# A change to a kernel

A Trainium2 kernel in Tile. Each change is traced through the code before it is run; then its result is given, and at the end why.

## The inputs

From the reference program:

~~~python
kernel_name = 'mk_conv_seq_d1_conv_nchw512_3e84c6'
def setup_inputs(seed: int = 0):
    np.random.seed(seed)
    _w = jnp.asarray
    def _rec_inputs():
        import jax
        import jax.numpy as jnp
        _gk = jax.random.key(seed)
        x = -0.0001732 + 1 * jax.random.normal(jax.random.fold_in(_gk, 1), (4, 512, 48, 48), jnp.float32)
        return x
    x = _rec_inputs()
    def _L0_conv_setup():
        import math
        import jax, jax.numpy as jnp
        import numpy as np
        EPS = 1e-05
        NUM_GROUPS = 32
        def _group_norm(x, scale, bias):
            b, c, h, w = x.shape
            xr = x.reshape(b, NUM_GROUPS, c // NUM_GROUPS, h, w)
            mean = xr.mean(axis=(2, 3, 4), keepdims=True)
            var = xr.var(axis=(2, 3, 4), keepdims=True)
            xn = ((xr - mean) * jax.lax.rsqrt(var + EPS)).reshape(b, c, h, w)
            return xn * scale[None, :, None, None] + bias[None, :, None, None]
        key = jax.random.key(seed)
        ks = jax.random.split(key, 4)
        B, C, H, W = (4, 512, 48, 48)
        return {'x': jax.random.normal(ks[0], (B, C, H, W), dtype=jnp.float32), 'gn_scale': jnp.ones((C,), dtype=jnp.float32), 'gn_bias': jnp.zeros((C,), dtype=jnp.float32), 'qkv_w': jax.random.normal(ks[1], (3 * C, C), dtype=jnp.float32) * (1.0 / math.sqrt(C)), 'qkv_b': jnp.zeros((3 * C,), dtype=jnp.float32), 'proj_w': jax.random.normal(ks[2], (C, C), dtype=jnp.float32) * (1.0 / math.sqrt(C)), 'proj_b': jnp.zeros((C,), dtype=jnp.float32), 'num_heads': 8}
    _L0_conv_all = _L0_conv_setup()
    _L0_conv_in = {k: v for k, v in _L0_conv_all.items() if k in ('gn_scale', 'gn_bias', 'qkv_w', 'qkv_b', 'proj_w', 'proj_b', )}
    del _L0_conv_all
    return {
        "x": x,
        "L0_conv_gn_scale": _L0_conv_in["gn_scale"],
        "L0_conv_gn_bias": _L0_conv_in["gn_bias"],
        "L0_conv_qkv_w": _L0_conv_in["qkv_w"],
        "L0_conv_qkv_b": _L0_conv_in["qkv_b"],
        "L0_conv_proj_w": _L0_conv_in["proj_w"],
        "L0_conv_proj_b": _L0_conv_in["proj_b"],
    }
~~~

## The kernel

This version passes the check below. Parts that the changes do not touch are left out, as marked.

~~~python
import math
from collections import deque
from contextlib import ExitStack
import numpy as np
import concourse.bass as bass
import concourse.tile as tile
from concourse import mybir
from concourse._compat import with_exitstack
from concourse.masks import make_identity
F32 = mybir.dt.float32
F32R = mybir.dt.float32r
F16 = mybir.dt.float16
# ... lines 13 to 18 left out
B, C, T = 4, 512, 48 * 48
HEADS, D = 8, 64
GROUP = C // 32
EPS = 1e-5
P = 128
NC = C // P
NPAIR = HEADS // 2
NG = B * NPAIR
NT = T // P
SCALE = float(np.float16(1.0 / math.sqrt(math.sqrt(D))))
BURST = 3
BEHIND = 2
# ... lines 31 to 34 left out
QB = 512
QBLOCKS = [(o, min(QB, T - o)) for o in range(0, T, QB)]
NQ = len(QBLOCKS)
# ... lines 38 to 50 left out
):
    nc = tc.nc
    const = ctx.enter_context(tc.tile_pool(name="const", bufs=1))
# ... lines 54 to 57 left out
    work = ctx.enter_context(tc.tile_pool(name="work", bufs=2))
    ps_s = ctx.enter_context(tc.tile_pool(name="ps_s", bufs=2, space=PSUM))
# ... lines 60 to 62 left out
    def load_x(b):
        chunks = []
        for c in range(NC):
# ... lines 66 to 69 left out
            chunks.append(t)
# ... lines 71 to 92 left out
    for sign, base in ((1, 0), (-1, GROUP - 1)):
        nc.gpsimd.affine_select(
# ... lines 95 to 97 left out
            fill=0.0,
# ... lines 99 to 106 left out
    nc.vector.tensor_scalar(bqk, bqkv[:, : 2 * NC], SCALE, None, ALU.mult)
    kq = []
    for s in range(2):
# ... lines 110 to 119 left out
        kq.append((ke, ko, qe, qo, vv))
    sums = []
    for s in range(2):
        t = const.tile([P, GTB], F32, name=f"sums{s}")
        nc.vector.memset(t, 1.0)
        sums.append(t)
    gab = {}
    def norm_items(b):
# ... lines 128 to 134 left out
        def finish():
# ... lines 136 to 142 left out
            nc.vector.tensor_tensor(dev2, dev, dev, ALU.mult)
            var = work.tile([P, NC], F32, tag="gvar", name=f"var_{b}")
            nc.vector.tensor_tensor(var, mv[:, :, 1], dev2, ALU.add)
# ... lines 146 to 148 left out
            nc.vector.tensor_scalar(veps, pv, EPS, None, ALU.add)
# ... lines 150 to 152 left out
            nc.vector.tensor_tensor(ga, rstd, gsc, ALU.mult)
            mga = work.tile([P, NC], F32, tag="mga", name=f"mga_{b}")
            nc.vector.tensor_tensor(mga, mean, ga, ALU.mult)
# ... lines 156 to 158 left out
        for c in range(NC):
            items.append((1.5, lambda c=c: chunk(c)))
        items.append((0.5, finish))
        return items
    def pair_items(g):
        b, pr = divmod(g, NPAIR)
# ... lines 165 to 167 left out
        def load_hn(key, j):
            t = blkp.tile([P, NC, GTB], F32, tag="blk", name=f"hn_{g}_{key}")
            ga, gb = gab[b]
            for c in range(NC):
                nc.gpsimd.tensor_scalar(
# ... lines 173 to 176 left out
                    ALU.mult,
                    ALU.add,
# ... lines 179 to 191 left out
        def project(part, key, name, done):
            for c in range(NC):
                def one(c=c):
                    mm(part, key, c, name)
                    if c == NC - 1:
                        done(pw[name])
                items.append((0.64, one))
        def put_qk(part, j, even, odd):
            def done(ps):
                col = part * NPAIR + pr
                for lo, t in ((0, even), (D, odd)):
                    nc.scalar.activation(
                        t[lo : lo + D, bass.ts(j, GTB)],
                        ps[lo : lo + D, :],
                        AF.Identity,
                        bias=bqk[lo : lo + D, col : col + 1],
                        scale=SCALE,
                    )
            return done
        def put_v(j):
            def done(ps):
                vt = work.tile([P, GTB], F16, tag="vt", name=f"vt_{g}_{j}")
                col = 2 * NPAIR + pr
                nc.scalar.activation(vt, ps, AF.Identity, bias=bqkv[:, col : col + 1])
                pt = ps_w.tile([P, GTPB, 2, D], F16, tag="pw", name=f"vtr_{g}_{j}")
                for i in range(GTPB):
                    nc.tensor.transpose(
                        pt[:, i, :, :].rearrange("p h d -> p (h d)"),
                        vt[:, bass.ts(i, P)],
                        ident,
                    )
                nc.vector.tensor_copy(vv[:, bass.ts(j, GTPB), :, 0:D], pt)
            return done
        def max_tile(j, i, s, mx):
            t0 = (j * GTPB + i) * P
            for h, (q, k) in enumerate(((qe, ke), (qo, ko))):
# ... lines 228 to 237 left out
        def put_max(j, mx):
# ... lines 239 to 244 left out
            for h, (lo, q) in enumerate(((D, qe), (0, qo))):
# ... lines 246 to 254 left out
        for j in range(GNB):
            items.append((0.0, lambda j=j: load_hn(("k", j), j)))
            project(1, ("k", j), f"k{j}", put_qk(1, j, ke, ko))
        for j in range(GNB):
            items.append((0.0, lambda j=j: load_hn(("qv", j), j)))
            project(0, ("qv", j), f"q{j}", put_qk(0, j, qe, qo))
            project(2, ("qv", j), f"v{j}", put_v(j))
# ... lines 262 to 264 left out
            items.append((0.0, new_mx))
            for i in range(GTPB):
                for s in range(GNB):
                    items.append(
                        (0.35, lambda j=j, i=i, s=s, mx=mx: max_tile(j, i, s, mx[0]))
                    )
            items.append((0.3, lambda j=j, mx=mx: put_max(j, mx[0])))
            items.append(("block", j))
        return items
    atts = {}
    def proj_items(b, j):
        cols = bass.ts(j, GTB)
        at, pw = {}, {}
        def load():
            at[0] = blkp.tile([P, NC, GTB], F32, tag="blk", name=f"a32_{b}_{j}")
            for c in range(NC):
                nc.gpsimd.tensor_copy(at[0][:, c, :], atts[b * NPAIR + c][:, cols])
        def one(o, c):
# ... lines 283 to 291 left out
            if c == NC - 1:
                xt = xs[b][o][:, cols]
                nc.vector.scalar_tensor_tensor(
                    xt, pw[o], bproj[:, o : o + 1], xt, ALU.add, ALU.add
# ... lines 296 to 298 left out
        for o in range(NC):
            for c in range(NC):
                items.append((0.64, lambda o=o, c=c: one(o, c)))
        return items
    def attend(g, items):
# ... lines 304 to 308 left out
        total = sum(w for w, _ in items) or 1.0
        done, nxt = 0.0, 0
# ... lines 311 to 314 left out
            ps = ps_s.tile([P, 2, 512], F32, tag="ps", name=f"ps_{g}_{k}")
# ... lines 316 to 325 left out
        def values(k):
# ... lines 327 to 350 left out
            for jj in (j - 1, j):
# ... lines 352 to 355 left out
                nc.gpsimd.tensor_tensor(
                    att[:, bass.ts(jj, GTB)], avs[jj], ib, ALU.mult
                )
        n = len(steps)
        for k in range(n + LAG):
# ... lines 361 to 363 left out
            while nxt < len(items) and done <= share:
                w, run = items[nxt]
                run()
                done += w
# ... lines 368 to 370 left out
        while nxt < len(items):
            items[nxt][1]()
            nxt += 1
    def merged(items, at_block):
        found = []
        for it in items:
            if it[0] == "block":
                found += at_block(it[1])
            else:
                found.append(it)
        return found
    nothing = lambda j: []
    for _, run in norm_items(0) + merged(pair_items(0), nothing):
        run()
    last = B * NPAIR - 1
    for g in range(last + 1):
        b, pr = divmod(g, NPAIR)
# ... lines 388 to 399 left out
        for _, run in proj_items(B - 1, j):
# ... lines 401 to 414 left out
):
    nc = tc.nc
    RES = NC
    const = ctx.enter_context(tc.tile_pool(name="const", bufs=1))
    xpool = ctx.enter_context(tc.tile_pool(name="xpool", bufs=1))
    qkp = ctx.enter_context(tc.tile_pool(name="qkp", bufs=3))
    vpool = ctx.enter_context(tc.tile_pool(name="vpool", bufs=1))
    apool = ctx.enter_context(tc.tile_pool(name="apool", bufs=1))
    ppool = ctx.enter_context(tc.tile_pool(name="ppool", bufs=3))
    work = ctx.enter_context(tc.tile_pool(name="work", bufs=2))
    small = ctx.enter_context(tc.tile_pool(name="small", bufs=2))
    dram = ctx.enter_context(tc.tile_pool(name="dram", bufs=4, space=DRAM))
    ps_s = ctx.enter_context(tc.tile_pool(name="ps_s", bufs=3, space=PSUM))
# ... lines 428 to 430 left out
    SPARE = {(1, 2): lambda c: ("res", RES), (1, 3): lambda c: (f"a32_{c}", 1)}
    def load_x(b, j, c, engine):
        o, n = QBLOCKS[j]
        name = f"x_{b}_{c}_{j}"
        if (b, j) in SPARE:
            tag, bufs = SPARE[b, j](c)
# ... lines 437 to 458 left out
    for c in range(NC):
        for j in range(NQ):
# ... lines 461 to 478 left out
        wproj[c] = work.tile([P, C], F32, tag="res", bufs=RES, name=f"wproj_{c}")
# ... lines 480 to 494 left out
    bq = const.tile([P, NC], F32, name="bq")
    bkq = const.tile([P, NC], F32, name="bkq")
    nc.gpsimd.tensor_scalar(bq, bqkv[:, :NC], SCALE, None, ALU.mult)
    nc.gpsimd.tensor_scalar(bkq, bqkv[:, NC : 2 * NC], SCALE, None, ALU.mult)
    nc.gpsimd.tensor_tensor(bkq, bkq, bq, ALU.subtract)
# ... lines 500 to 502 left out
            return ps_s.tile([P, 2, QB], F32, tag="ps", name=name)[:, 0, :]
# ... lines 504 to 508 left out
    ALL = range(NC)
# ... lines 510 to 513 left out
    def stats(b, j, c):
        if b not in stat:
            stat[b] = small.tile([P, NC, NQ, 6], F32, tag="st", bufs=1, name=f"st_{b}")
        nc.vector.bn_stats(stat[b][:, c, j, :], hn[b, c, j])
    def aggregate(b, chunks=ALL):
# ... lines 519 to 524 left out
    def group_scale(b, chunks=ALL):
# ... lines 526 to 533 left out
        nc.vector.tensor_scalar(veps, grouped[:, :, 1], EPS, None, ALU.add)
        rstd = small_tile(NGROUP, "rstd")
        nc.gpsimd.tensor_tensor(rstd, veps, mhalf, ALU.pow)
        both = small_tile(SQ * 2, "both").rearrange("p (s c) -> p s c", s=2)
        spread = both.rearrange("p s (g j) -> p s g j", g=NGROUP)
        nc.vector.tensor_copy(
            spread[:, 0], grouped[:, :, 0:1].to_broadcast((P, NGROUP, GROUP))
        )
        coef[b, chunks[0]] = both, spread, rstd
    def coefficients(b, chunks=ALL):
        both, spread, rstd = coef.pop((b, chunks[0]))
        nc.vector.tensor_copy(
            spread[:, 1], rstd.unsqueeze(2).to_broadcast((P, NGROUP, GROUP))
        )
        cols = small_tile(SQ * 2, "cols").rearrange("p (s c) -> p s c", s=2)
        nc.vector.transpose(cols, both)
        cs = slice(chunks[0], chunks[-1] + 1)
        ga, mga, gb = (
            small.tile([P, NC], F32, tag=f"{n}{chunks[0] % 2}", name=f"{n}_{b}")[:, cs]
            for n in ("ga", "mga", "gb")
        )
        nc.vector.tensor_tensor(ga, cols[:, 1, cs], gsc[:, cs], ALU.mult)
        nc.vector.tensor_tensor(mga, cols[:, 0, cs], ga, ALU.mult)
        nc.vector.tensor_tensor(gb, gbi[:, cs], mga, ALU.subtract)
        for i, c in enumerate(chunks):
            ab[b, c] = ga[:, i : i + 1], gb[:, i : i + 1]
    def norm(b, j, c):
        t = hn[b, c, j]
        ga, gb = ab[b, c]
        nc.vector.tensor_scalar(t, t, ga, gb, ALU.mult, ALU.add)
    def norm_chunk(b, c):
        ga, gb = ab[b, c]
        for j in range(NQ):
            t = hn[b, c, j]
            nc.scalar.activation(t, t, AF.Identity, bias=gb, scale=ga)
    def piece(us, run, first=False, last=False, when=None):
        return [us, run, first, last, when, 0, NG]
    def chain_pieces(us, one, steps):
        def run(chunks):
            for c in chunks:
                one(c)
        return [
            piece(us * len(chunks), lambda chunks=chunks: run(chunks), i == 0, last)
            for i, chunks in enumerate(steps)
            for last in (i == len(steps) - 1,)
# ... lines 579 to 585 stand in the diff
        pw = {0: bank}
        def one(c):
            if g not in qk:
                qk[g] = [
                    qkp.tile([P, T], F16, tag=a, name=f"{a}_{g}") for a in ("q", "k")
                ]
            if c == 0 and bank is None:
                pw[0] = chain_bank(f"pqk_{g}_{part}_{j}")
            w0 = part * C + pr * P
            for lo in (0, D):
                nc.tensor.matmul(
                    pw[0][lo : lo + D, :n],
                    wqkv[:, c, w0 + lo : w0 + lo + D],
                    hn[b, c, j],
                    start=(c == 0),
                    stop=(c == NC - 1),
                )
            def evacuate():
                col = part * NPAIR + pr
                nc.vector.tensor_scalar(
                    qk[g][part][:, o : o + n],
                    pw[0][:, :n],
                    bqkv[:, col : col + 1],
                    SCALE,
                    ALU.add,
                    ALU.mult,
                )
            if bank is not None:
                return evacuate
            if c == NC - 1:
                evacuate()
        return one
    def qk_chain(g, part, j):
        n = QBLOCKS[j][1]
        steps = qk_steps(g, part, j)
        return chain_pieces(n / 600.0, steps, HALVES if n == QB else WHOLE)
    HALF = QB // 2
    wino = []
    parts, weights, sent = {}, {}, {}
    pool_work = deque()
    def x_of(g, j, upper, second):
        b = g // NPAIR
        return [
            hn[b, 2 * upper + c, j][:, second * HALF : (second + 1) * HALF]
            for c in range(2)
        ]
    def w_of(g, part, upper):
        w0 = part * C + g % NPAIR * P
        return wqkv[:, 2 * upper : 2 * upper + 2, w0 : w0 + P]
    def weight_sums(g):
        a11, a12, a21, a22 = (w_of(g, part, up) for part in (0, 1) for up in (0, 1))
        s = [
            work.tile([P, 2, P], F32, tag=f"s{i}", bufs=1, name=f"s{i}_{g}")
            for i in range(4)
        ]
        nc.gpsimd.tensor_tensor(s[0], a21, a22, ALU.add)
        nc.gpsimd.tensor_tensor(s[2], a11, a21, ALU.subtract)
        nc.gpsimd.tensor_tensor(s[1], s[0], a11, ALU.subtract)
        nc.gpsimd.tensor_tensor(s[3], a12, s[1], ALU.subtract)
        weights[g] = s
    def x_sums(k, which):
        g, j = wino[k]
        b11, b12, b21, b22 = (x_of(g, j, up, sec) for up in (0, 1) for sec in (0, 1))
        if which == 4:
            t = parts[k, 2]
            ins = b21, [t[:, 0], t[:, 1]]
        else:
            t = work.tile([P, 2, HALF], F32, tag=f"t{which}", name=f"t{which}_{g}_{j}")
            if which == 1:
                ins = b12, b11
            elif which == 3:
                ins = b22, b12
            else:
                ins = b22, [parts[k, 1][:, 0], parts[k, 1][:, 1]]
        for c in range(2):
            nc.gpsimd.tensor_tensor(t[:, c], ins[0][c], ins[1][c], ALU.subtract)
        parts[k, which] = t
    def free(k, which):
# ... lines 664 to 669 stand in the diff
        return b == 0 or all((b, j, c) in normed for c in ALL)
    def prepare(upto, count):
        while pool_work and count > 0:
            k, which = pool_work[0]
            if k > upto or not there(k) or not free(k, which):
                return
            pool_work.popleft()
            if which == 0:
                weight_sums(wino[k][0])
            else:
                x_sums(k, which)
            count -= 1
    def ready_for(k, which):
        while pool_work and pool_work[0] <= (k, 9) and (k, which) not in parts:
            assert there(pool_work[0][0]) and free(*pool_work[0])
            prepare(k, 1)
    def temp(n, tag, name):
        return work.tile([P, n], F32, tag=tag, bufs=1, name=name)
    def product(to, w, xs):
        for c in range(2):
            for lo in (0, D):
                nc.tensor.matmul(
                    to[lo : lo + D, :],
                    w[:, c, lo : lo + D],
                    xs[c],
                    start=(c == 0),
                    stop=(c == 1),
                )
    def halves_of(t):
        return [t[:, 0], t[:, 1]]
    def wino_pieces(g, js):
        b, pr = divmod(g, NPAIR)
        first = len(wino)
        for j in js:
            k = len(wino)
            if not wino or wino[-1][0] != g:
                pool_work.append((k, 0))
            wino.append((g, j))
            pool_work.extend((k, which) for which in (1, 3, 2))
        col = slice(pr, pr + 1)
        u3 = {}
        def two_banks(name):
            bank = chain_bank(name)
            return bank[:, :HALF], bank[:, HALF:]
        def scaled(engine, to, ps, other):
            engine.scalar_tensor_tensor(to, ps, SCALE, other, ALU.mult, ALU.add)
        def one(i, j):
            if g not in qk:
                qk[g] = [
                    qkp.tile([P, T], F16, tag=a, name=f"{a}_{g}") for a in ("q", "k")
                ]
            p1, p2 = two_banks(f"p12_{g}_{j}")
            product(p1, w_of(g, 0, 0), x_of(g, j, 0, 0))
# ... lines 723 to 729 stand in the diff
            ready_for(k, 2)
            p6, p7 = two_banks(f"p67_{g}_{j}")
            product(p6, weights[g][1], halves_of(parts[k, 2]))
            product(p7, weights[g][2], halves_of(parts[k, 3]))
            sent[k, 2] = True
            x_sums(k, 4)
            u2 = parts[k, "u2"] = temp(HALF, "u2q", f"u2q_{g}_{j}")
            scaled(nc.vector, u2, p6, parts[k, "t1"])
# ... lines 738 to 760 stand in the diff
                product(p4, w_of(g, 1, 1), halves_of(parts[first + i, 4]))
                sent[first + i, 4] = True
            o = QBLOCKS[js[0]][0]
            to = qk[g][1][:, o : o + 2 * QB].rearrange("p (a t) -> p a t", a=2)
            scaled(
                nc.vector,
                to[:, :, :HALF],
                last_bank[0].rearrange("p (a t) -> p a t", a=2),
                u3[0].rearrange("p (a t) -> p a t", a=2),
            )
        us = QB / 300.0
        found = []
# ... lines 773 to 778 stand in the diff
    def small_pieces(g, j):
        n = QBLOCKS[j][1]
        bank, evacuate = {}, []
        def one_part(part):
            if part == 0:
                bank[0] = chain_bank(f"pqk_{g}_{j}")
            one = qk_steps(g, part, j, bank[0][:, part * n : (part + 1) * n])
            for c in ALL:
                done = one(c)
            evacuate.append(done)
            if part == 1:
                for done in evacuate:
# ... lines 791 to 797 stand in the diff
    def group_pieces(g, js):
        return wino_pieces(g, js) if len(js) == 2 else small_pieces(g, *js)
    vv = {}
    def v_chain(b, half, i):
        cols = bass.ts(half, C // 2)
        pw = {}
        def one(a):
            if a == 0:
                if i == 0:
                    vv[b, half] = vpool.tile(
                        [P, NT, C // 2], F16, tag=f"v{half}", name=f"v{half}_{b}"
                    )
                pw[0] = chain_bank(f"pv_{b}_{half}_{i}").rearrange(
                    "p (a n) -> p a n", a=2
                )
            at = (i + a) * P % QB
            for c in range(NC):
                for lo in (0, D):
                    nc.tensor.matmul(
                        pw[0][lo : lo + D, a, :],
                        hn[b, c, i * P // QB][:, at + lo : at + lo + D],
                        wqkv[:, c, 2 * C + half * C // 2 :][:, : C // 2],
                        start=(c == 0),
                        stop=(c == NC - 1),
                    )
            if a == 1:
                nc.vector.tensor_tensor(
                    vv[b, half][:, i : i + 2, :],
                    pw[0],
                    bv[:, cols].unsqueeze(1).to_broadcast((P, 2, C // 2)),
# ... lines 828 to 834 stand in the diff
    fetches, order = [], deque()
    proj_list = [
        (j, range(m, m + QB // n))
        for j, (_, n) in enumerate(QBLOCKS)
        for m in range(0, NC, QB // n)
    ]
    def rows_of(dram_tensor, b, j, chunks):
        o, n = QBLOCKS[j]
        found = dram_tensor[b, chunks[0] * P : (chunks[-1] + 1) * P, o : o + n]
        return found.rearrange("(m p) n -> p m n", p=P)
    def residual(b, j, chunks):
        n = QBLOCKS[j][1]
        if in_two(b, j):
            tag = f"x{chunks[0]}_{(j - NQ + 2) % 3}"
            xt = xpool.tile([P, QB], F32, tag=tag, name=f"r_{b}_{j}_{chunks[0]}")
        else:
            xt = work.tile(
                [P, QB], F32, tag="res", bufs=RES, name=f"r_{b}_{j}_{chunks[0]}"
            )
        xt = xt.rearrange("p (m n) -> p m n", n=n)
        nc.sync.dma_start(xt, rows_of(x, b, j, chunks))
        res[b, j, chunks[0]] = xt
    def in_two(b, j):
        return b == B - 1 and j >= NQ - 3
    def left_over(b, j):
        return b == B - 1 and j >= NQ - 2
    def att32(b, j, pairs=range(NC)):
        o, n = QBLOCKS[j]
        for c in pairs:
            if left_over(b, j):
                t = xpool.tile([P, n], F32R, tag=f"x{c}_{j}", name=f"a32_{b}_{j}_{c}")
            else:
                t = work.tile(
                    [P, QB], F32R, tag=f"a32_{c}", bufs=1, name=f"a32_{b}_{j}_{c}"
                )
            at32[b, j, c] = t[:, :n]
            if b * NPAIR + c == NG - 1:
                source = atts[NG - 1][:, o : o + n]
            else:
                source = fetched[b, j][:, c, :n]
            nc.scalar.copy(at32[b, j, c], source)
        if pairs != LAST:
            next_fetch()
    def fetch(b, j):
        o, n = QBLOCKS[j]
# ... lines 880 to 886 left out
        fetch_at[b, j] = now[0]
    def next_fetch():
        if order:
            at, b, j = order.popleft()
            fetches.append((max(at, now[0] + 1), b, j))
    def is_fetched(b, j):
        return lambda: fetch_at.get((b, j), now[0]) + 2 <= now[0]
    def proj_chain(b, j, m, ps, pairs=range(NC)):
        n = QBLOCKS[j][1]
        steps = [(c, w) for c in pairs for w in (whi, wlo)]
        for i, (c, w) in enumerate(steps):
# ... lines 898 to 905 left out
    def proj_run(b, j, chunks, pairs=range(NC), bank=None):
        n = QBLOCKS[j][1]
# ... lines 908 to 910 left out
        for m, ps in zip(chunks, places):
            proj_chain(b, j, m, ps, pairs)
        xt = res[b, j, chunks[0]]
        def evacuate():
            if pairs == LAST:
                ps = bank[:, : len(chunks) * n].rearrange("p (m n) -> p m n", n=n)
                nc.vector.tensor_tensor(xt, ps, xt, ALU.add)
            else:
                for i, m in enumerate(chunks):
                    bias = bproj[:, m : m + 1]
                    nc.vector.scalar_tensor_tensor(
                        xt[:, i], places[i], bias, xt[:, i], ALU.add, ALU.add
# ... lines 923 to 926 left out
    def proj_piece(b, j, chunks, pairs=range(NC), ahead=None):
        def run():
            evacuate, store = proj_run(b, j, chunks, pairs)
            evacuate()
            if pairs != FIRST:
                loads.append((now[0] + 1, store))
            if ahead is not None:
                loads.append((now[0] + 1, ahead))
        return piece(QB / 290.0 * len(pairs) / NC, run, True, True)
    def proj_pieces(b, j):
        def ahead(k):
            if k < len(proj_list) and not in_two(b, proj_list[k][0]):
                residual(b, *proj_list[k])
        def begin():
            att32(b, j, LAST if in_two(b, j) else range(NC))
            if j == 0:
                ahead(0)
                ahead(1)
        pairs = LAST if in_two(b, j) else range(NC)
        chains = [
            proj_piece(b, j, chunks, pairs, lambda k=k: ahead(k + 2))
            for k, (jj, chunks) in enumerate(proj_list)
# ... lines 949 to 951 left out
        return [piece(0.0, begin, when=when)], chains
# ... lines 953 to 955 left out
    for g in range(NG):
        for j, (o, n) in enumerate(QBLOCKS):
            count = NT * n // QB // BURST
            stream += [(g, j, k, k == count - 1) for k in range(count)]
    per_pair = len(stream) // NG
    per_batch = per_pair * NPAIR
    def scores(u):
        g, j, k, _ = u
        o, n = QBLOCKS[j]
        per = QB // n
        qt, kt = qk[g]
        pt = ppool.tile([P, BURST, 2, QB], F16, tag="p", name=f"p_{g}_{j}_{k}")
        for r in range(BURST):
            ps = ps_s.tile([P, 2, QB], F32, tag="ps", name=f"ps_{g}_{j}_{k}_{r}")
# ... lines 970 to 982 left out
    def values(u):
        g, j, k, last = u
        b, pr = divmod(g, NPAIR)
        o, n = QBLOCKS[j]
# ... lines 987 to 1007 left out
    def add(u):
# ... lines 1009 to 1013 left out
        if j >= NQ - 2 and g == NG - 1 and (last or j == NQ - 1):
            acc[g, j].append(pt)
            return
        before = acc[g, j][0]
# ... lines 1018 to 1024 left out
        nc.vector.tensor_tensor(t, before, pt, ALU.add)
        if last:
            for r in range(1, BURST):
                nc.vector.tensor_tensor(t[:, 0], t[:, 0], t[:, r], ALU.add)
            acc[g, j] = [t[:, :1]]
    def add_up(g, j, bank=None, more=False):
        o, n = QBLOCKS[j]
# ... lines 1032 to 1041 left out
        for i, (t, r, a) in enumerate(steps):
            for h in range(2):
                lo = h * D
                nc.tensor.matmul(
# ... lines 1046 to 1049 left out
                    stop=(i == len(steps) - 1 and not more),
                )
        if more:
            acc[g, j] = []
            open_sums.add((g, j))
        return sl
    def rows(g, j, sl):
        o, n = QBLOCKS[j]
# ... lines 1058 to 1064 left out
    def divide_here(g, j, source, products, engine):
        o, n = QBLOCKS[j]
        inv = work.tile([P, QB], F32, tag="rows", name=f"inv_{g}_{j}")
        nc.vector.reciprocal(inv[:, :n], source[:, :n])
        engine.tensor_tensor(
            atts[g][:, o : o + n], products[:, :n], inv[:, :n], ALU.mult
        )
    def check_sums(g, j):
        n = QBLOCKS[j][1]
        sm = sums[g, j][:, :, : n // P]
        ok = fine.rearrange("p (h i) -> p h i", h=2)[:, :, : n // P]
        for op, limit in ((ALU.is_ge, SUM_MIN), (ALU.is_le, SUM_MAX)):
# ... lines 1077 to 1079 left out
            nc.gpsimd.tensor_tensor(ok, ok, t, ALU.mult)
    def invert(g, j):
        n = QBLOCKS[j][1]
# ... lines 1083 to 1090 left out
    def spread(g, j):
        n = QBLOCKS[j][1]
# ... lines 1093 to 1099 left out
    def divide(g, j):
        o, n = QBLOCKS[j]
        b, pr = divmod(g, NPAIR)
# ... lines 1103 to 1106 left out
        nc.gpsimd.tensor_tensor(
            to, avx.pop((g, j))[:, :n], ibs.pop((g, j))[:, :n], ALU.mult
        )
        if g < NG - 1:
# ... lines 1111 to 1113 left out
            loads.append((now[0] + 1, lambda: nc.sync.dma_start(at, to)))
    beside = []
    def put(pieces, after=0, need=NG):
        for p in pieces:
            p[5], p[6] = max(p[5], after), need
        beside.extend(pieces)
    def put_run(run, *args, when=None, after=0):
        put([piece(0.05, lambda: run(*args), when=when)], after)
    def reload(b, j):
        def run():
            load_block(b, j)
            n = now[0] + 3
            for c in range(NC):
                tasks.append((n, 0.65, lambda c=c: stats(b, j, c)))
            if j == NQ - 1:
                tasks.append((n, 0.65, lambda: aggregate(b)))
                tasks.append((n, 1.2, lambda: group_scale(b)))
                tasks.append((n, 0.9, lambda: coefficients(b)))
                for jj in range(NQ):
                    for c in range(NC):
                        run = lambda jj=jj, c=c: normalize(b, jj, c)
                        tasks.append((n, 0.55, run))
        loads.append((now[0] + 1, run))
    def normalize(b, j, c):
        norm(b, j, c)
        normed[b, j, c] = now[0]
    def do_tasks(room):
        while tasks and tasks[0][0] <= now[0] and room > 0:
            _, us, run = tasks.popleft()
            run()
            room -= us
    def put_qk(g, groups=GROUPS):
        for js in groups:
            put(group_pieces(g, js), (g - 2) * per_pair - 1, g)
    def put_v(b, half, tiles=range(0, NT, 2)):
        for i in tiles:
            g = b * NPAIR + 2 * half
            pieces = v_chain(b, half, i)
            last = (b, i * P // QB, NC - 1)
            if half == 0:
                pieces[0][4] = lambda last=last: normed.get(last, now[0]) < now[0]
            put(pieces, (g - 2) * per_pair + 1, g)
    ends = [i for i, u in enumerate(stream) if u[3]]
    projs = {(b, j): proj_pieces(b, j) for b in range(B) for j in range(NQ)}
    def ready(b, j):
        if b < B - 1:
            return BEHIND + 9
        return BEHIND + (4 if j == NQ - 3 else 5)
    def put_convert(b, j):
        end = ends[((b + 1) * NPAIR - 1) * NQ + j]
        put(projs[b, j][0], end + ready(b, j))
    def put_proj(b, j, ahead=None):
        end = ends[((b + 1) * NPAIR - 1) * NQ + j]
        for p in projs[b, j][1]:
            if ahead:
                put_run(*ahead.pop(0))
            put([p], end + ready(b, j) + 1)
    def put_first(b, j):
        for jj, chunks in proj_list:
            if jj == j:
                put([proj_piece(b, j, chunks, FIRST)])
    for b in range(B - 1):
        for j in range(NQ):
            order.append((ends[((b + 1) * NPAIR - 1) * NQ + j] + BEHIND + 7, b, j))
# ... lines 1178 to 1183 stand in the diff
        if b == 0:
            for i, js in enumerate(GROUPS):
                for c in (2 * i, 2 * i + 1):
                    if c < NC:
                        put_run(load_wproj, c)
                    if c >= 2:
                        put_run(split_wproj, c - 2)
# ... lines 1191 to 1217 stand in the diff
            put_convert(b, 0)
            put_proj(b, 0)
            put_convert(b, 1)
            put_proj(b, 1)
# ... lines 1222 to 1246 stand in the diff
    ]
    chains = [qk_steps(0, *a, banks[i // 2][:, i % 2, :]) for i, a in enumerate(six)]
    def all_stats(c):
        for j in range(NQ):
            stats(0, j, c)
        aggregate(0, (c,))
    all_stats(0)
    group_scale(0, (0,))
    for c in range(NC):
        for j in range(NQ):
            if j == 2:
                coefficients(0, (c,))
                norm_chunk(0, c)
            if c + 1 < NC:
                stats(0, j, c + 1)
        if c + 1 < NC:
            aggregate(0, (c + 1,))
            group_scale(0, (c + 1,))
        for i, chain in enumerate(chains):
            evacuate = chain(c)
            if c == NC - 1 and i % 2 == 1:
                before()
                evacuate()
            before = evacuate
    for j in range(1, NQ):
        for p in qk_chain(0, 0, j):
            p[1]()
    for i in range(0, NT, 2):
        for p in v_chain(0, 0, i):
            p[1]()
    alone[0] = False
    credit = [0.0]
    def issue():
        us, run = beside.pop(0)[:2]
        run()
        credit[0] -= us
    def pace(n):
        rate, work = 0.0, 0.0
        for p in beside:
            us, need = p[0], p[6]
            work += us
            left = min(need * per_pair, len(stream) - 4) - n
            rate = max(rate, work / max(left, 1))
        credit[0] = min(credit[0] + rate, 4.0)
    def fill(n, tasks_too=True):
        idle = beside and beside[0][4] and not beside[0][4]()
        if ended(n - 1):
            room = 1.1 if idle else 0.0
# ... lines 1295 to 1301 stand in the diff
        while beside:
            us, _, first, last, when, after = beside[0][:6]
            if after > n or (first and closed) or (when and not when()):
                break
            if us > 0.1 and credit[0] < us / 2:
                break
            issue()
            closed = closed or last
        if tasks_too:
            turn = next((p[7] for p in beside if len(p) > 7), None)
            if turn is not None:
                prepare(turn + 1, 2)
    def wanted(g):
        while any(p[6] <= g for p in beside):
            while loads:
                loads.popleft()[1]()
            while tasks:
                tasks.popleft()[2]()
            issue()
            credit[0] = max(credit[0], 0.0)
    ended = lambda n: 0 <= n < len(stream) and stream[n][3]
    end = len(stream)
    soon = ends[-3:-1]
    def block_at(n):
        return stream[n][:2] if ended(n) and n not in soon else None
    for n in range(end):
        now[0] = n
        while loads and loads[0][0] <= n:
            loads.popleft()[1]()
        while fetches and fetches[0][0] <= n:
            fetch(*fetches.pop(0)[1:])
        summed = block_at(n - BEHIND - 1)
        pace(n)
        if summed:
            rows(*summed, add_up(*summed))
        wanted(stream[n][0])
        scores(stream[n])
        if n > 0:
# ... lines 1340 to 1347 stand in the diff
            check_sums(*block_at(n - BEHIND - 2))
            invert(*block_at(n - BEHIND - 2))
        if block_at(n - BEHIND - 3):
            spread(*block_at(n - BEHIND - 3))
        for late in (4, 5):
            found = block_at(n - BEHIND - late)
            if found and late == (4 if found[0] == NG - 1 else 5):
                divide(*found)
        if not summed:
            fill(n)
        if n - BEHIND in soon:
            g, j = stream[n - BEHIND][:2]
            sx = rows(g, j, add_up(g, j))
            if n - BEHIND == soon[1]:
                divide_here(g, j, sx, avx[g, j], nc.gpsimd)
        if n - BEHIND - 1 == soon[0]:
            check_sums(g, j)
            invert(g, j)
        if n - BEHIND - 2 == soon[0]:
            spread(g, j)
            divide(g, j)
    g, b, j = NG - 1, B - 1, NQ - 1
    n = QBLOCKS[j][1]
    values(stream[-2])
    while loads:
        loads.popleft()[1]()
    check_sums(g, NQ - 2)
    att32(b, NQ - 2, LAST)
    sl = ps_s.tile([P, 2, QB], F32, tag="ps", name="sl_last")[:, 0, :]
    add_up(g, j, sl, more=True)
    add(stream[-1])
    values(stream[-1])
    add_up(g, j, sl)
    every = fine.shape[1] + n
    fines = work.tile([P, QB], F32, tag="rows", name="fines")[:, :every]
    ok = work.tile([P, QB], F32, tag="avx", name="ok")[:, :n]
    nc.scalar.copy(fines[:, :n], sl[:, :n])
    nc.gpsimd.tensor_scalar(ok, fines[:, :n], SUM_MIN, None, ALU.is_ge)
    nc.gpsimd.tensor_scalar(fines[:, :n], fines[:, :n], SUM_MAX, None, ALU.is_le)
    nc.gpsimd.tensor_tensor(fines[:, :n], fines[:, :n], ok, ALU.mult)
    nc.gpsimd.tensor_copy(fines[:, n:], fine)
    divide_here(g, j, sl, av[0], nc.vector)
    att32(b, j, LAST)
    while beside or loads:
        while loads:
            loads.popleft()[1]()
        if beside:
# ... lines 1395 to 1397 left out
    for i, (jj, chunks) in enumerate(rest):
        if i % 2 == 0:
            banks = ps_s.tile([P, 2, QB], F32, tag="ps", name=f"rest_{i}")
        ends_of.append(proj_run(b, jj, chunks, LAST, banks[:, i % 2, :]))
    good = small.tile([P, 1], F32, tag="good", bufs=1, name="good")
    pf = small_bank("count")[:1, :1]
    for i, (evacuate, store) in enumerate(ends_of):
        if i == NC - 1:
            nc.vector.tensor_reduce(good, fines, AX.X, ALU.add)
# ... lines 1407 to 1412 left out
def group_norm_attention(ctx: ExitStack, tc: tile.TileContext, *args):
# ... lines 1414 to 1418 left out
    with tc.manual_schedule(engines=engines):
        fast_path(tc, flag, *args)
# ... lines 1421 to 1426 left out
    with tc.If(fails > 0):
        general_path(tc, *args)
# ... lines 1429 to 1436 left out
):
# ... lines 1438 to 1451 left out
    args = [
        nc.dram_tensor(n, a.shape, mybir.dt.from_np(a.dtype), kind="ExternalInput").ap()
# ... lines 1454 to 1456 left out
    with tile.TileContext(nc) as tc:
        group_norm_attention(tc, *args, out)
    r = run_bass_kernel_spmd(nc, [arrays], core_ids=[0])
    return r.results[0]["out_dram"].reshape(B, C, 48, 48)
~~~

## The check

Each version is built for the chip and then run in the instruction-level simulator with its race detector on. The run must end, and the outputs must be finite and agree with the reference within bounds. A version can fail by a data race, a semaphore race, a deadlock, NaN or inf, wrong values, a read of memory that it has not written, or a refusal by the build. The simulator fills memory that was never written with NaN and refuses most reads of bytes that still belong to an earlier tile. Tile gives a tile its slot at its first write; tiles of one tag take their slots in the order in which the code first writes them, while other ready work may be reordered; a deadlock over slots is found when the kernel is built.

## Change 1, to the kernel above

~~~diff
--- before.py
+++ after.py
@@ -579,7 +579,7 @@
         ]
     HALVES = (range(NC // 2), range(NC // 2, NC))
     WHOLE = (range(NC),)
-    qk, normed = {}, {}
+    qk, normed, now = {}, {}, [0]
     def qk_steps(g, part, j, bank=None):
         b, pr = divmod(g, NPAIR)
         o, n = QBLOCKS[j]
@@ -664,6 +664,10 @@
         if which == 0:
             return k == 0 or (k - 1, 3) in sent
         return k < 2 or (k - 2, {1: 3, 2: 4, 3: 2}[which]) in sent
+    def is_normed(b, j):
+        if b == 0:
+            return None
+        return lambda: all(normed.get((b, j, c), now[0]) < now[0] for c in ALL)
     def there(k):
         g, j = wino[k]
         b = g // NPAIR
@@ -723,7 +727,7 @@
             product(p2, w_of(g, 0, 1), x_of(g, j, 1, 0))
             o = QBLOCKS[j][0]
             t1 = parts[first + i, "t1"] = temp(HALF, "t1q", f"t1q_{g}_{j}")
-            nc.scalar.activation(t1, p1, AF.Identity, bias=bq[:, col], scale=SCALE)
+            nc.vector.tensor_scalar(t1, p1, SCALE, bq[:, col], ALU.mult, ALU.add)
             scaled(nc.vector, qk[g][0][:, o : o + HALF], p2, t1)
         def two(i, j):
             k = first + i
@@ -738,23 +742,21 @@
             if i == 0:
                 u3[0] = temp(2 * HALF, "u3k", f"u3k_{g}_{j}")
             u = u3[0][:, i * HALF : (i + 1) * HALF]
-            nc.scalar.activation(u, p7, AF.Identity, bias=bkq[:, col], scale=SCALE)
-            nc.gpsimd.tensor_tensor(u, u, u2, ALU.add)
+            scaled(nc.vector, u, p7, u2)
         def three(i, j):
             k = first + i
+            u = u3[0][:, i * HALF : (i + 1) * HALF]
+            nc.scalar.activation(u, u, AF.Identity, bias=bkq[:, col])
             ready_for(k, 1)
             p5, p3 = two_banks(f"p53_{g}_{j}")
             product(p5, weights[g][0], halves_of(parts[k, 1]))
             product(p3, weights[g][3], x_of(g, j, 1, 1))
             sent[k, 3] = True
             o = QBLOCKS[j][0] + HALF
-            c5 = temp(HALF, "p5", f"p5_{g}_{j}")
             u4 = temp(HALF, "u4q", f"u4q_{g}_{j}")
-            nc.scalar.activation(c5, p5, AF.Copy, scale=SCALE)
             scaled(nc.vector, u4, p5, parts[k, "u2"])
             scaled(nc.vector, qk[g][0][:, o : o + HALF], p3, u4)
-            u = u3[0][:, i * HALF : (i + 1) * HALF]
-            nc.gpsimd.tensor_tensor(qk[g][1][:, o : o + HALF], c5, u, ALU.add)
+            scaled(nc.vector, qk[g][1][:, o : o + HALF], p5, u)
         def four():
             banks = two_banks(f"p4_{g}_{js[0]}")
             for i, p4 in enumerate(banks):
@@ -773,6 +775,7 @@
         for i, j in enumerate(js):
             for run in (one, two, three):
                 p = piece(us, lambda run=run, i=i, j=j: run(i, j), True, True)
+                p[4] = is_normed(b, j)
                 found.append(p + [first + i])
         found.append(piece(us, four, True, True) + [first + 1])
         return found
@@ -791,7 +794,7 @@
                     done()
         us = n / 150.0
         return [
-            piece(us, lambda: one_part(0), True, False),
+            piece(us, lambda: one_part(0), True, False, is_normed(g // NPAIR, j)),
             piece(us, lambda: one_part(1), False, True),
         ]
     GROUPS = ((0, 1), (2, 3), (4,))
@@ -828,7 +831,6 @@
                     ALU.add,
                 )
         return chain_pieces(1.72, one, (range(1), range(1, 2)))
-    now = [0]
     tasks, loads = deque(), deque()
     atts, res, at32 = {}, {}, {}
     atd, fetched, fetch_at = {}, {}, {}
@@ -1178,6 +1180,40 @@
     for j in (NQ - 2, NQ - 3, NQ - 1, 0, 1):
         order.append((ends[(NG - 2) * NQ + j] + BEHIND + 7, B - 1, j))
     next_fetch()
+    def taken(put_one, *args, **more):
+        mark = len(beside)
+        put_one(*args, **more)
+        found, beside[mark:] = beside[mark:], []
+        chains = []
+        whole = True
+        for p in found:
+            if whole:
+                chains.append([])
+            chains[-1].append(p)
+            whole = p[3] or p[0] < 0.1
+        return chains
+    def put_mixed(one, two):
+        size = [sum(map(len, chains)) for chains in (one, two)]
+        done = [0, 0]
+        lists = [deque(one), deque(two)]
+        while lists[0] or lists[1]:
+            i = int(
+                not lists[0]
+                or bool(lists[1])
+                and (done[1] + 0.5) * size[0] < (done[0] + 0.5) * size[1]
+            )
+            chain = lists[i].popleft()
+            done[i] += len(chain)
+            beside.extend(chain)
+    def put_v_blocks(b, half, blocks):
+        for j in blocks:
+            o, n = QBLOCKS[j]
+            put_v(b, half, range(o // P, (o + n) // P, 2))
+    def put_projs(b, blocks, ahead=None):
+        for j in blocks:
+            put_proj(b, j, ahead)
+            if j + 1 < NQ:
+                put_convert(b, j + 1)
     for b in range(B):
         g = b * NPAIR
         old = b - 1
@@ -1191,27 +1227,23 @@
                 put_qk(g + 1, (js,))
             for block in SPARE:
                 put_run(reload, *block)
-        put_qk(g + 2)
         late = [js for js in GROUPS if (b + 1, js[0]) in SPARE]
         early = [js for js in GROUPS if js not in late]
-        tiles = {j: range(o // P, (o + n) // P, 2) for j, (o, n) in enumerate(QBLOCKS)}
-        for js in early:
-            for j in js:
-                put_v(b, 1, tiles[j])
+        put_mixed(
+            taken(put_qk, g + 2), taken(put_v_blocks, b, 1, [j for js in early for j in js])
+        )
+        lies = any(block[0] == b for block in SPARE)
+        if b > 0 and not lies:
+            put_convert(old, 0)
         if b == B - 1:
-            put_qk(g + 3, GROUPS[:-1])
-            put_convert(old, 0)
-            put_qk(g + 3, GROUPS[-1:])
             ahead = [
                 (residual, b, j, chunks)
                 for j in (NQ - 2, NQ - 3, NQ - 1)
                 for jj, chunks in proj_list
                 if jj == j
             ]
-            for j in range(NQ):
-                put_proj(old, j, ahead)
-                if j + 1 < NQ:
-                    put_convert(old, j + 1)
+            put_mixed(taken(put_qk, g + 3), taken(put_projs, old, range(2)))
+            put_projs(old, range(2, NQ), ahead)
             for j in (NQ - 2, NQ - 3, NQ - 1):
                 put_run(att32, b, j, FIRST, when=is_fetched(b, j))
                 put_first(b, j)
@@ -1222,25 +1254,21 @@
             put_convert(b, NQ - 3)
             put_proj(b, NQ - 3)
             continue
-        for js in early:
-            if js == GROUPS[-1] and b > 0:
+        chains = taken(put_projs, old, range(2)) if b > 0 and not lies else []
+        for i, js in enumerate(early):
+            if lies and js == early[-1]:
                 put_convert(old, 0)
-            put_qk(g + 3, (js,))
+            count = len(chains) // (len(early) - i)
+            put_mixed(taken(put_qk, g + 3, (js,)), chains[:count])
+            chains = chains[count:]
             for j in js:
                 put_run(reload, b + 1, j)
         for js in late:
-            for j in js:
-                put_v(b, 1, tiles[j])
-            put_qk(g + 3, (js,))
+            put_mixed(taken(put_qk, g + 3, (js,)), taken(put_v_blocks, b, 1, js))
         if b > 0:
-            for j in range(NQ - 1):
-                put_proj(old, j)
-                put_convert(old, j + 1)
-        put_v(b + 1, 0)
-        if b > 0:
-            put_proj(old, NQ - 1)
-        put_qk(g + 4)
-        put_qk(g + 5)
+            put_projs(old, range(0 if lies else 2, NQ - 1))
+        put_mixed(taken(put_qk, g + 4), taken(put_v, b + 1, 0))
+        put_mixed(taken(put_qk, g + 5), taken(put_projs, old, (4,)) if b > 0 else [])
     six = [(1, j) for j in range(NQ)] + [(0, 0)]
     banks = [
         ps_s.tile([P, 2, QB], F32, tag="ps", name=f"ps_{i}") for i in range(3)
@@ -1295,7 +1323,7 @@
         elif ended(n - BEHIND - 1):
             room = 1.1 if idle else 0.5
         else:
-            room = 2.4 if idle else 1.1
+            room = 2.4 if idle else 0.8
         if tasks_too:
             do_tasks(room)
         closed = False
@@ -1340,8 +1368,6 @@
             add(stream[n - 1])
         if summed:
             fill(n)
-        elif beside and credit[0] > 2.6:
-            fill(n, False)
         if n >= BEHIND:
             values(stream[n - BEHIND])
         if block_at(n - BEHIND - 2):
~~~

### Trace

1. Hunks in order.
 - `now` moves up beside `qk, normed`; the later `now = [0]` goes.
 - `is_normed` is new and reads `normed` and `now`.
 - `one`: t1 moves from ScalarE to VectorE (PSUM p1 to SBUF `t1q`).
 - `two`: `u` becomes one VectorE op on p7 and u2; the GpSimd add goes.
 - `three`: a ScalarE in-place bias add on `u`; the `p5` tag goes; K's second half is a VectorE op on p5 and `u`.
 - `p[4]` is set on wino pieces; `small_pieces` gets a `when`.
 - `taken`, `put_mixed`, `put_v_blocks`, `put_projs` are new.
 - The queue for each batch is reordered: tags `x*`, `res`, `a32_*`, `v0`/`v1`.
 - Task room goes from 1.1 to 0.8, and the second `fill` goes.

2. Is the arithmetic kept? Before: u = SCALE*p7 + bkq, then + u2. Now `scaled(nc.vector, u, p7, u2)` gives SCALE*p7 + u2, and `three` adds `bias=bkq[:, col]` at default scale. `four` reads `u3[0]` after `three` has run for i=0 and i=1, so both halves of 256 columns hold the bias. Old K half: SCALE*p5 + u; new: `scaled(..., p5, u)`, the same. t1 = p1*SCALE + bq, also the same. Values agree to rounding.

3. Are the operands legal? `tensor_scalar(t1, p1, SCALE, bq[:, col], ...)` has one PSUM tensor, an immediate and a [P,1] scalar. Each `scaled` has one PSUM input (p7 or p5) and one fp32 SBUF input. The Trainium skill's PSUM page allows VectorE one PSUM tensor input, so these hold. The ScalarE op is SBUF to SBUF over the same elements, all starting at partition 0. Nothing new is given to GpSimd.

4. Can the new engine order cycle? In `three`, ScalarE waits on VectorE's `u` from `two`, which waits on p7 from TensorE, all issued earlier. VectorE's last op waits on that ScalarE op, also earlier. p5 is now read twice by VectorE, and the bank holding p5/p3 is freed after those reads. `u3k` and `u2q` with bufs=1 are rewritten in a later `two`, after their readers are written. Every edge points backward in program order. p5 is complete before p3's `start` clears bits in the shared bank, so no partial sum is lost.

5. `is_normed`: `normed.get(..., now[0]) < now[0]` is false while a key is absent. It is called only when pieces are built, after `normed` and `now` exist. Batch 0 returns None, so the initial and first-batch pieces do not wait. p[4] is set before `p + [first + i]` copies the list, so it survives, and `put` then fills indices 5 and 6. Can a front piece wait for a reload queued behind it? At b=0 the reloads (1,2),(1,3),(1,0),(1,1),(1,4) all precede g+4. At later b, reloads follow each g+3 group and again precede g+4. No.

6. `taken`: the right side is evaluated first, so `found` keeps the pieces and `beside` is trimmed in place. Chains: a wino piece has last=True, one chain each; a small pair (True,False),(False,True) makes one chain; a v pair likewise; a convert with us 0.0 stands alone. `put_mixed` keeps each list's order, and with an empty second list i stays 0.

7. Does the order of `wino` still match issue order? `wino_pieces` appends on construction. Each mix contains only one qk list, appended before the next is built, and v and proj lists add nothing to `wino`. So the assert in `ready_for` finds (k-1,3), (k-2,3), (k-2,2), (k-2,4) sent.

8. Slot reuse for x, b=0: early=(0,1),(4,), late=(2,3). v(0,1) blocks 0,1,4 are in the first mix; g+3 on (0,1) precedes reload(1,0),(1,1), and g+3 on (4,) precedes reload(1,4). Blocks 2,3 of batch 1 sit in `res` and `a32_*`. v tiles begin at i=0, so `vv[0,1]` is created first.
 b=1: `lies` is true. All readers of hn[1,c,2] and hn[1,c,3] queued at b=1 (g+2, v(1,1), g+3 on (2,3)) precede `put_convert(old, 0)`, which comes at early[-1]=(4,). Then blocks 0..3 with converts 1..4, then block 4. The tags are released properly.

9. b=2: convert(1,0) follows the first mix. `put_projs(1, range(2))` gives 4+1+4+1 = 10 chains, split 3, 3, 4. Order p0 x4, c1, p1 x4, c2 is kept, so each `a32_*` rewrite follows its readers. Then range(2,4) ends with c4, and block 4 comes last.
 b=3: blocks 0,1 are mixed with g+3 and blocks 2..4 take `ahead`. `ahead` holds 4+4+2 = 10 residuals; the pieces of blocks 2,3,4 also number 4+4+2 = 10, so every residual is queued. Those residuals overwrite x tags 0, 2, 1 of batch 3 only after g+3 and v(3,1) are queued. This exact count closes the missing-residual question.

10. V tiles: v(b+1,0) has `after` = (g+2)*27+1 (per_pair is 6*4+3=27). The last read of `vv[b,0]`, values of stream[(g+2)*27-1], is issued at that same n, ahead of `fill(n)`, as n-3 ended only one step later. The mix may put v first (8 < 9), which delays qk by two steps and breaks nothing.

11. Throughput with one `fill` per step: at most one whole chain per step. By step 54 the queue needs 15 + 20 + 8 + 11 = 54 chains, so a few may fall to `wanted(2)`. That path flushes loads and tasks before each `issue`, so normalised blocks exist and `there` holds. It ignores `when`, and does not flush `fetches`; could it run a convert before its fetch? No convert lies in the queue before b=1. Later, about 96 chains meet 108 steps a batch. For b=2, c1 and c2 are several chains apart, and c1's own `next_fetch` fires one step later, so a miss needs several chains forced at one step. Convert `after` values, at most 27g+10, lie before g+3's 27(g+1)-1. The fetch predicate lines 949 to 951 are left out. This stays a small risk.

12. The room of 0.8 still admits two 0.65 or two 0.55 tasks per step, since the loop tests room > 0. Late tasks are flushed by `wanted`. Removing the `p5` tag returns SBUF, and no tag is added.

13. Weighing: no certain fault was met. The riskiest new access is the ScalarE in-place write of `u` between VectorE's write and VectorE's reads; it closes because `u3[0]` is one tile whose accesses Tile orders. The residual doubt is a forced convert without its fetch, which would stop the build. The forecast is a pass.

Verdict before the run: it passes the check (chance of passing: 77 in 100).

### Result

The version passed the check. It also gave the right result on a Trainium2 chip.

## Why change 1 passed

A near version deadlocked:

~~~text
DeadlockException: Deadlock detected!
Tile r_0_0_0_6408 (needed by I-6409, InstDMACopy from kernel.py::853) is waiting for a slot of tag 'res' of pool 'work' (bufs=4); all of that tag's slots are held by x_1_0_2_1175, x_1_1_2_1177, x_1_2_2_1179, x_1_3_2_1181.
Tile a32_0_0_0_6400 (needed by I-6401, InstTensorCopy from kernel.py::873) is waiting for a slot of tag 'a32_0' of pool 'work' (bufs=1); all of that tag's slots are held by x_1_0_3_1183.
Tile ps_5_1_1_0_6454 (needed by I-6455, InstMatmult from kernel.py::972) is waiting for a slot of tag 'ps' of pool 'ps_s' (bufs=3); all of that tag's slots are held by ps_5_1_0_0_6415, ps_5_1_0_1_6419, ps_5_1_0_2_6423.
[cut]
~~~

From that version to this one (the hunks that bear on the fault; 5 others are left out):

~~~diff
--- before.py
+++ after.py
@@ -1229,5 +1233,6 @@
             taken(put_qk, g + 2), taken(put_v_blocks, b, 1, [j for js in early for j in js])
         )
-        if b > 0:
+        lies = any(block[0] == b for block in SPARE)
+        if b > 0 and not lies:
             put_convert(old, 0)
         if b == B - 1:
@@ -1250,6 +1255,8 @@
             put_proj(b, NQ - 3)
             continue
-        chains = taken(put_projs, old, range(2)) if b > 0 else []
+        chains = taken(put_projs, old, range(2)) if b > 0 and not lies else []
         for i, js in enumerate(early):
+            if lies and js == early[-1]:
+                put_convert(old, 0)
             count = len(chains) // (len(early) - i)
             put_mixed(taken(put_qk, g + 3, (js,)), chains[:count])
@@ -1260,5 +1267,5 @@
             put_mixed(taken(put_qk, g + 3, (js,)), taken(put_v_blocks, b, 1, js))
         if b > 0:
-            put_projs(old, (2, 3))
+            put_projs(old, range(0 if lies else 2, NQ - 1))
         put_mixed(taken(put_qk, g + 4), taken(put_v, b + 1, 0))
         put_mixed(taken(put_qk, g + 5), taken(put_projs, old, (4,)) if b > 0 else [])
~~~

The easiest place to break was batch 1. Its x blocks 2 and 3 lie in `res` and `a32_*`, because `SPARE` names `(1, 2)` and `(1, 3)`. Their last queued readers are the g+3 pieces on `(2, 3)`. Converting block 0 of batch 0 writes `a32_{c}` in `att32` and loads residuals into `res` through `ahead(0)`.

The near version queued that convert under `if b > 0`, before any g+3 group. Its message shows the result: `a32_0_0_0_6400` waits for `x_1_0_3_1183`, and `r_0_0_0_6408` waits for the four `x_1_*_2` tiles. The readers that would free them stand later in issue order. The `ps` wait of pair 5 is likely a consequence, with ScalarE stuck behind the copy; the score lines are left out.

This version sets `lies` for batch 1, skips the early convert, leaves `chains` empty, and queues `put_convert(old, 0)` only when `js == early[-1]`, that is `(4,)`, after `(2, 3)`. The projections of blocks 0 to 3 then follow through `range(0 if lies else 2, NQ - 1)`, and block 4 comes with the g+5 pieces. The kernel before the change kept the same order with `if js == GROUPS[-1] and b > 0`.

The deciding rule, that when all slots of its tag are held a tile gets one only after an old holder's last use, comes from the message and the code.

The trace in hindsight. One count is off by one. Step 11 needs 53 chains by step 54, not 54: in the last mix `put_mixed` places the final `four` piece of g+3, whose need is 3, behind the last v chain, so `wanted(2)` does not ask for it. The conclusion of step 11 does not change. Step 8 decided it: it put the readers of `hn[1,c,2]` and `hn[1,c,3]` before `put_convert(old, 0)`, which is the order whose absence deadlocked the near version.

Recounted and holding: 10 chains split 3, 3, 4; 10 residuals; 27 steps a pair; 96 chains against 108 steps.

Step 13 named the ScalarE write of `u` as the riskiest access; the slot order of step 8 was riskier. Step 11 rested partly on the left-out fetch predicate. The build and run settle step 11's doubt about a convert forced without its fetch for this schedule.

To carry over. When a change reorders queued work, check for each tag lent to another kind of tile (here `res` and `a32_*` holding x blocks) that every reader of the lodger is queued before the first write of the tile that takes the lodger's slot.
